# A change to a kernel

A Trainium2 kernel in raw Bass. Each change is traced through the code before it is run; then its result is given, and at the end why.

## The inputs

The reference program's inputs, by name, type and shape:

~~~text
L0_attn_x: float32 [16, 512, 128]
L0_attn_ln1_g: float32 [128]
L0_attn_ln1_b: float32 [128]
L0_attn_WQ: float32 [128, 128]
L0_attn_bQ: float32 [128]
L0_attn_WK: float32 [128, 128]
L0_attn_bK: float32 [128]
L0_attn_WV: float32 [128, 128]
L0_attn_bV: float32 [128]
L0_attn_WO: float32 [128, 128]
L0_attn_bO: float32 [128]
L0_attn_Wg: float32 [128, 128]
L0_attn_bg: float32 [128]
L0_attn_A: float32 [64]
L0_attn_Bw: float32 [128, 64]
L0_attn_Cw: float32 [64, 128]
L0_attn_ln2_g: float32 [128]
L0_attn_ln2_b: float32 [128]
L0_attn_W1: float32 [128, 512]
L0_attn_b1: float32 [512]
L0_attn_W2: float32 [512, 128]
L0_attn_b2: float32 [128]
L0_ffn_norm_weight: float32 [128]
L0_ffn_gate_weight: bfloat16 [8, 128]
L0_ffn_gate_bias: bfloat16 [8]
L0_ffn_mlp1_weight: bfloat16 [8, 256, 128]
L0_ffn_mlp1_bias: bfloat16 [8, 256]
L0_ffn_mlp2_weight: bfloat16 [8, 128, 128]
L0_ffn_mlp2_bias: bfloat16 [8, 128]
~~~

## The kernel

This version passes the check below. Parts that the changes do not touch are left out, as marked.

~~~python
from contextlib import ExitStack
import numpy as np
import concourse.bass as bass
from concourse import mybir
ALU = mybir.AluOpType
ACT = mybir.ActivationFunctionType
AX = mybir.AxisListType
F32 = mybir.dt.float32
BF16 = mybir.dt.bfloat16
B, T, D = 16, 512, 128
P = 128
NT = T // P
H, DH = 16, 8
NPAIR = H // 2
HG = 4
NG = H // HG
NCH = NG * NT
N = 64
DFF = 512
NJ = DFF // P
E, I = 8, 128
VW = 32
NPART = 3
SHIFT = 6 * DH
EPS = 1e-5
LIMIT, ALPHA = 7.0, 1.702
G_LIMIT = float(LIMIT / (1.0 + np.exp(-ALPHA * LIMIT)))
SCALE = float(1.0 / np.sqrt(np.float32(DH)))
NEG = -1e30
TIE = -1e-37
CONSTS = 4
class Signal:
    def __init__(self, sem, per):
        self.sem, self.per = sem, per
def build(nc, a, out):
    with ExitStack() as ctx:
        def sb(name, shape, dt=F32):
            return ctx.enter_context(nc.sbuf_tensor(name, shape, dt))
        def signal(name, per):
            return Signal(ctx.enter_context(nc.semaphore(name)), per)
        ps = ctx.enter_context(nc.psum_tensor("ps", [P, 8, 512], F32))
        def bank(k):
            return ps[:, k, :]
        def bank_t(k):
            return ps[:, k, :].rearrange("p (t d) -> p t d", t=NT)
        def bank_bf2(k):
            return ps[:, k, :].bitcast(BF16)[:, T:]
        def bank_bf(k):
            return ps[:, k, :].bitcast(BF16)[:, 0:T]
# ... lines 50 to 73 left out
        b2st = sb("b2st", [P, P], BF16)
        xl = sb("xl", [P, 2, NT, D])
        stats = sb("stats", [P, NT, 6])
        mv = sb("mv", [P, NT, 2])
# ... lines 78 to 101 left out
        NPT = 4
# ... lines 103 to 149 left out
        ident_set = signal("ident_set", 1)
        masks_set = signal("masks_set", 1)
        weights_in = signal("weights_in", 1)
        experts_in = signal("experts_in", 1)
# ... lines 154 to 156 left out
        consts = signal("consts", 1)
        x_in = signal("x_in", 16)
        xr_in = signal("xr_in", 16)
        xn_copied = signal("xn_copied", 16)
# ... lines 161 to 165 left out
        out_st = signal("out_st", 16)
        stats_ok = signal("stats_ok", 2)
        mv_ok = signal("mv_ok", 1)
        r1_step = signal("r1_step", 2)
        r2_step = signal("r2_step", 4)
        xn_ok = signal("xn_ok", 2)
        xc_ok = signal("xc_ok", 1)
# ... lines 173 to 245 left out
        def apart(eng, b):
            if not isinstance(b, int):
                eng.sem_inc(spare[eng], 1)
        def set_spare(eng, name):
            spare[eng] = ctx.enter_context(nc.semaphore(name))
        def done(signal, batch, count=None):
            value = batch * signal.per + (signal.per if count is None else count)
            if isinstance(value, int) and value <= 0:
                return blank_set.sem, 1
            return signal.sem, value
        x_d = a["x"].rearrange("b (t p) d -> b p t d", p=P)
        o_d = out.rearrange("b (t p) d -> b p t d", p=P)
        def row_of(v):
            return v.rearrange("(o d) -> o d", o=1).broadcast_to([P, v.shape[0]])
        def col_of(v, n=1):
            return v.rearrange("(j p) -> p j", j=n)
        WEIGHTS = [
# ... lines 263 to 266 left out
        LATER_WEIGHTS = [
# ... lines 268 to 275 left out
        EXPERTS = [
# ... lines 277 to 279 left out
        BLANKS = [
# ... lines 281 to 283 left out
        two_ones = float(np.array([0x3F803F80], np.uint32).view(np.float32)[0])
        LATER_BLANKS = [
            (kd[0][:].rearrange("p n t -> p (n t)").bitcast(F32), two_ones), (zrow[:], 0.0), (cp[:], 0.0),
            (qz[0][:], 0.0), (st[:], 0.0),
        ]
        ONES = [(st[N:N + 1], 1.0), *((va[:, i, :, :, DH:DH + 1], 1.0) for i in range(2))]
        ALL_BLANKS = len(BLANKS) + len(LATER_BLANKS)
        N_MASKS = 3 + NPART
        qk_d = nc.dram_tensor("qk_parts", (2, P, 6, T), BF16, kind="Internal").ap()
        nm_d = nc.dram_tensor("minus_maxima", (NPART * H, T), BF16, kind="Internal").ap()
        def at(tensor, b):
            return tensor[b] if isinstance(b, int) else tensor[bass.ds(b, 1)].rearrange("o p t d -> (o p) t d")
        block = ctx.enter_context(nc.Block())
        def schedule(eng, body):
            for b in range(-2, 2):
                body(b, b % 2)
            with eng.Fori(1, B // 2 - 1) as pair:
                body(2 * pair, 0)
                body(2 * pair + 1, 1)
            for b in range(B - 2, B + 1):
                body(b, b % 2)
        def has(b, lo=0):
            return not isinstance(b, int) or lo <= b < B
        def all_set(eng):
            for s, n in ((blank_set, ALL_BLANKS + len(ONES)), (va_set, 1), (ident_set, 2), (weights_in, 16 * len(WEIGHTS)),
                         (later_weights_in, 16 * len(LATER_WEIGHTS)), (consts, CONSTS)):
                eng.wait_ge(s.sem, n)
        def start(b, which):
            return isinstance(b, int) and b == which
        @block.sync
        def _(sp):
            sp.dma_start(xl[:, 0], at(x_d, 0)).then_inc(x_in.sem, 16)
            for dst, src in WEIGHTS:
                sp.dma_start(dst, src).then_inc(weights_in.sem, 16)
            sp.wait_ge(blank_set.sem, len(BLANKS))
            for dst, src in LATER_WEIGHTS:
                sp.dma_start(dst, src, allow_slow_non_contiguous=True).then_inc(later_weights_in.sem, 16)
            def body(b, q):
                if start(b, -2):
                    sp.wait_ge(*done(stats_ok, 0))
                    sp.dma_start(xl[:, 1], at(x_d, 1)).then_inc(x_in.sem, 16)
                elif has(b + 2) and not start(b, -1):
                    sp.wait_ge(*done(xn_ok, b))
                    sp.dma_start(xl[:, q], at(x_d, b + 2)).then_inc(x_in.sem, 16)
                if has(b - 1):
                    sp.wait_ge(*done(ob_ok, b - 1))
                    sp.dma_start(at(o_d, b - 1), ob[:]).then_inc(out_st.sem, 16)
                if has(b):
                    sp.dma_start(xr[:], at(x_d, b)).then_inc(xr_in.sem, 16)
                if start(b, -2):
                    all_set(sp)
                if has(b + 2):
                    sp.wait_ge(*done(stacks_in, b + 1))
                    for n, parts in enumerate((qp, kp)):
                        sp.wait_ge(*done(qklo_ok, b + 2, n + 1))
                        for first, count in ((0, 3), (3, 2), (5, 1)):
                            src = parts[:, 0:count] if n else \
                                parts[:, 3 - count:4 - count].to_broadcast([P, count, T])
                            sp.dma_start(qk_d[n, :, first:first + count], src).then_inc(qk_out.sem, 16)
                    if start(b, -1):
                        sp.wait_ge(stacks_set.sem, 2)
                    sp.wait_ge(*done(sT_ps, b))
                    sp.wait_ge(*done(qk_out, b + 2))
                    for par in range(2):
                        first = 64 * par
                        sp.dma_start(qz[q][first + SHIFT:first + SHIFT + NPART, :, par],
                                     zrow[:].unsqueeze(1).to_broadcast([NPART, NPAIR, T])).then_inc(stacks_in.sem, 16)
                        for n, dst in enumerate((qz[q][first:first + SHIFT, :, par], kd[q][first:first + SHIFT])):
                            src = qk_d[n].rearrange("(p two d) c t -> two (d c) p t", two=2, d=DH)[par]
                            sp.dma_start(dst, src).then_inc(stacks_in.sem, 16)
                if has(b + 1):
                    sp.wait_ge(*done(nmT_ok, b + 1))
                    sp.wait_ge(*done(shift_in, b))
                    sp.dma_start(nm_d, nmT[:]).then_inc(nm_out.sem, 16)
                    sp.wait_ge(*done(nm_out, b + 1))
                    for par in range(2):
                        sp.dma_start(qz[1 - q][64 * par + SHIFT:64 * par + SHIFT + NPART, :, par],
                                     nm_d.rearrange("(r p two) t -> two r p t", r=NPART, two=2)[par]).then_inc(shift_in.sem, 16)
                if has(b + 1):
                    sp.wait_ge(*done(xn_ok, b + 1))
                    sp.wait_ge(*done(x1_ok, b))
                    sp.dma_start(xnr[:], xn[:, 1 - q]).then_inc(xn_copied.sem, 16)
                    sp.wait_ge(*done(xc_ok, b + 1))
                    sp.wait_ge(*done(z_ok, b))
                    sp.dma_start(xcr[:], xc[:, 1 - q]).then_inc(xc_copied.sem, 16)
# ... lines 369 to 371 left out
        def _(pe):
            pe.wait_ge(ident_set.sem, 2)
            pe.wait_ge(experts_in.sem, 16 * len(EXPERTS))
            for k in range(6):
                for c in range(4):
                    if k < 4:
                        src = m1raw[:, 2 * k + c // 2, c % 2, :]
                    else:
                        src = m2raw[:, 4 * (k - 4) + c, :]
                    mm = nc.tensor.transpose(bank_bf(k)[:, P * c:P * (c + 1)], src, identb[:])
                mm.then_inc(expert_ps.sem, 1)
            pe.wait_ge(weights_in.sem, 16 * len(WEIGHTS))
            def score_t(b, q, n):
# ... lines 385 to 388 left out
                if n >= 2:
                    pe.wait_ge(*done(exp_ok, b, n - 1))
                else:
                    pe.wait_ge(*done(hid_ok, b - 1))
                    if isinstance(b, int) and b == 0:
                        for s in (st_ok, qkr_ok, v_ok):
                            pe.wait_ge(*done(s, b + 1))
                w_q = 2 * P if j < NT - 1 else P
                for pr in range(2):
                    p = 2 * g + pr
# ... lines 399 to 402 left out
            def score(b, q, n, pr):
                g, i = n // NT, n % NT
                if n == 0:
                    pe.wait_ge(*done(stacks_in, b))
                    pe.wait_ge(*done(gc_ok, b - 2, E))
                    pe.wait_ge(*done(gpre_ok, b))
                else:
                    pe.wait_ge(*done(mx_ok, b, 2 * n - 1 + pr))
                lo = 0 if i else P
                o = bank(4 + pr).rearrange("p (r k) -> p r k", r=2)
                p = 2 * g + pr
# ... lines 414 to 419 left out
            def values(b, q, n):
                g, j = n // NT, n % NT
                pe.wait_ge(*done(pt_ok, b, n + 1))
                if n == 0:
                    pe.wait_ge(*done(v_ok, b))
                    pe.wait_ge(*done(s_ok, b - 1))
                    if isinstance(b, int) and b == 0:
                        pe.wait_ge(*done(lg_ok, b + 1))
                elif j == 0:
                    pe.wait_ge(*done(ot_ok, b, g))
                w_q = 2 * P if j < NT - 1 else P
                for c in range(HG):
                    mm = nc.tensor.matmul(ps[32 * c:32 * (c + 1), 6, P * j:P * j + w_q], va[:, q, j, HG * g + c, :],
# ... lines 433 to 435 left out
            def turn_out(b, g):
                pe.wait_ge(*done(ot_ok, b, g + 1))
                if g == 0:
                    pe.wait_ge(*done(cb_ok, b - 1))
                else:
                    pe.wait_ge(*done(ao_ok, b, g))
                for t in range(NT):
                    mm = nc.tensor.transpose(bank_t(7)[:, t], ot[:, P * t:P * (t + 1)], ident[:])
                mm.then_inc(ott_ps.sem, 1)
            def turn4(k, src):
                for t in range(NT):
                    mm = nc.tensor.transpose(k[:, P * t:P * (t + 1)], src(t), identb[:] if src(t).dtype == BF16 else ident[:])
                return mm
            def body(b, q):
                main, nxt, nx2 = has(b), has(b + 1), has(b + 2)
                def turn_h0():
                    pe.wait_ge(*done(h0_ok, b + 2))
                    if main:
                        pe.wait_ge(*done(exp_ok, b, NCH))
                    else:
                        for s in (st_ok, qkr_ok, v_ok):
                            pe.wait_ge(*done(s, b + 1))
                    turn4(bank(0), lambda t: h0[:, t]).then_inc(hT_ps.sem, 1)
                def project_qk():
                    pe.wait_ge(*done(hT_ok, b + 2))
                    nc.tensor.matmul(bank(1), wq[:], hT[:], start=True, stop=True).then_inc(q_ps.sem, 1)
                    nc.tensor.matmul(bank(2), wk[:], hT[:], start=True, stop=True).then_inc(k_ps.sem, 1)
                def project_uv():
                    nc.tensor.matmul(bank(0), bw[:], hT[:], start=True, stop=True).then_inc(u_ps.sem, 1)
                    for t in range(NT):
                        mm = nc.tensor.matmul(bank_t(3)[:, t], hT[:, P * t:P * (t + 1)], wv[:], start=True, stop=True)
                    mm.then_inc(v_ps.sem, 1)
                if start(b, -2):
                    pe.wait_ge(expert_sb.sem, 6)
                if nx2 and not main:
                    turn_h0()
                    project_qk()
                    project_uv()
                if start(b, -1):
                    all_set(pe)
                    pe.wait_ge(masks_set.sem, N_MASKS)
                for n in range(NCH + 4):
                    if nxt and n < NCH:
# ... lines 479 to 513 left out
                if nx2:
                    for s in ((nmT_ok, cT_ok) if nxt else ()):
                        pe.wait_ge(*done(s, b + 1))
                    if not main:
                        pe.wait_ge(*done(gpre_ok, b + 1))
                    for t in range(NT):
                        mm = nc.tensor.matmul(bank_t(5)[:, t], hT[:, P * t:P * (t + 1)], wg[:], start=True, stop=True)
                    mm.then_inc(g_ps.sem, 1)
                def up(e):
# ... lines 523 to 526 left out
                    if e == 1:
                        pe.wait_ge(*done(s1_ok, b))
                    elif e >= 2:
                        pe.wait_ge(*done(ga_ok, b, e - 1))
                        pe.wait_ge(*done(gc_ok, b, e - 1))
# ... lines 532 to 534 left out
                def down(e):
                    pe.wait_ge(*done(act_ok, b, e + 1))
                    for t in range(NT):
                        mm = nc.tensor.matmul(bank_t(7)[:, t], act_t[:, e % 3, P * t:P * (t + 1)], m2[:, e], start=False,
                                              stop=e == E - 1, skip_group_check=True)
                    mm.then_inc(down_ps.sem, 1)
                def router():
                    turn4(bank_bf(6), lambda t: nf[:, t]).then_inc(nfT_ps.sem, 1)
                def logits():
                    pe.wait_ge(*done(nfn_ok, b + 2))
                    for t in range(NT):
                        mm = nc.tensor.matmul(bank(6)[:, T // 2 + E * t:T // 2 + E * (t + 1)], nfn[:, P * t:P * (t + 1)], gw[:], start=True, stop=True)
                    mm.then_inc(lg_ps.sem, 1)
                def mlp_up(j):
                    if j == 0:
                        pe.wait_ge(*done(h2T_ok, b))
                    elif j == 1:
                        pe.wait_ge(*done(ga_ok, b, E - 1))
                    elif j == 3:
                        pe.wait_ge(*done(gc_ok, b, E - 1))
                    nc.tensor.matmul(bank((6, 0, 1, 2)[j]), w1[:, P * j:P * (j + 1)], h2T[:], start=True, stop=True).then_inc(w1_ps.sem, 1)
                if main:
# ... lines 557 to 592 left out
                    mm.then_inc(w2_ps.sem, 1)
                elif nx2:
                    pe.wait_ge(later_weights_in.sem, 16 * len(LATER_WEIGHTS))
                    pe.wait_ge(*done(nf_ok, b + 2))
# ... lines 597 to 602 left out
        def _(act):
            for dst, src in EXPERTS:
                act.dma_start(dst, src).then_inc(experts_in.sem, 16)
            for k in range(6):
                act.wait_ge(expert_ps.sem, k + 1)
                dst = m1[:, 2 * k:2 * k + 2].rearrange("p e s i -> p (e s i)") if k < 4 else \
                    m2[:, 4 * (k - 4):4 * (k - 3)].rearrange("p e d -> p (e d)")
                nc.scalar.activation(dst, bank_bf(k), ACT.Copy).then_inc(expert_sb.sem, 1)
            def body(b, q):
                main, nxt, nx2 = has(b), has(b + 1), has(b + 2)
                if has(b - 1):
                    act.wait_ge(*done(z_ok, b - 1))
                    act.wait_ge(*done(w_ok, b - 2))
# ... lines 616 to 622 left out
                def cast_x():
                    act.wait_ge(*done(xn_ok, b + 2))
                    act.wait_ge(*done(xc_copied, b))
                    nc.scalar.activation(xc[:, q], xn[:, q], ACT.Copy).then_inc(xc_ok.sem, 1)
                def norm_h(t):
                    act.wait_ge(*done(r2_step, b + 2))
                    act.wait_ge(*done(hT_ps, b + 1))
                    nc.scalar.activation(h0[:, t], xn[:, q, t], ACT.Copy, scale=r2[:, t:t + 1]).then_inc(h0_ok.sem, 1)
                def hT_in():
                    act.wait_ge(*done(hT_ps, b + 2))
                    act.wait_ge(*done(g_ps, b + 1))
                    nc.scalar.activation(hT[:], bank(0), ACT.Identity, bias=cols["ln1_b"][:], scale=cols["ln1_g"][:]).then_inc(hT_ok.sem, 1)
                def qk_in():
                    act.wait_ge(*done(qk_out, b + 1))
                    for n, (signal_ps, dst, bias) in enumerate(((q_ps, qp, "bQ"), (k_ps, kp, "bK"))):
                        act.wait_ge(*done(signal_ps, b + 2))
                        nc.scalar.activation(dst[:, 0], bank(1 + n), ACT.Identity, bias=cols[bias][:]).then_inc(qkhi_ok.sem, 1)
                if nx2 and not main:
                    cast_x()
                    for t in range(NT):
# ... lines 643 to 649 left out
                for n in range(NCH + 4):
                    if main and n < NCH:
                        act.wait_ge(*done(sT_ps, b, n + 1))
                        if n >= NPT:
                            act.wait_ge(*done(pv_ps, b, n - NPT + 1))
                        else:
                            act.wait_ge(*done(pv_ps, b - 1, NCH - NPT + n + 1))
                        w_q = 2 * P if n % NT < NT - 1 else P
                        src = ps[:, 2 * (n % 2):2 * (n % 2) + 2, :].rearrange("p c (r q) -> p (c r) q", r=2)[:, :, 0:w_q]
                        nc.scalar.activation(pt[:, n % NPT, :, 0:w_q], src, ACT.Exp, scale=SCALE).then_inc(exp_ok.sem, 1)
# ... lines 660 to 684 left out
                def router_in():
                    act.wait_ge(*done(nfT_ps, b + 2))
                    act.wait_ge(*done(nfT_ok, b + 1))
                    act.wait_ge(*done(lg_ps, b + 1))
                    nc.scalar.activation(nfn[:], bank_bf(6), ACT.Copy).then_inc(nfn_ok.sem, 1)
                if main:
# ... lines 691 to 693 left out
                    for e in range(E):
                        act.wait_ge(*done(up_ps, b, e + 1))
                        if e >= 2:
                            act.wait_ge(*done(gc_ok, b, e - 1))
                        else:
                            act.wait_ge(*done(gc_ok, b - 1))
                        act.wait_ge(*(done(act_ok, b, e - 1) if e >= 2 else done(act_ok, b - 1)))
                        nc.scalar.activation(lin[:, e % 2], bank(3 * (e % 2) + 1), ACT.Identity, bias=mbias[:, e, 1:2]).then_inc(lin_ok.sem, 1)
                        nc.scalar.activation(ga[:, e % 2], bank(3 * (e % 2)), ACT.Gelu_apprx_sigmoid, bias=mbias[:, e, 0:1]).then_inc(ga_ok.sem, 1)
# ... lines 703 to 705 left out
                            act.wait_ge(*done(h2T_ps, b))
                            act.wait_ge(*done(w1_ps, b - 1))
                            nc.scalar.activation(h2T[:], bank(6), ACT.Identity, bias=cols["ln2_b"][:], scale=cols["ln2_g"][:]).then_inc(h2T_ok.sem, 1)
                    for j, k in enumerate((6, 0, 1, 2)):
                        act.wait_ge(*done(w1_ps, b, j + 1))
                        if j == 0:
                            act.wait_ge(*done(w2_ps, b - 1))
                        nc.scalar.activation(hid[:, j], bank(k), ACT.Gelu, bias=b1c[:, j:j + 1]).then_inc(hid_ok.sem, 1)
                    act.wait_ge(*done(down_ps, b))
                    act.wait_ge(*done(z_ok, b - 1))
                    nc.scalar.activation(cb[:], bank_t(7), ACT.Copy).then_inc(cb_ok.sem, 1)
                elif nx2:
                    router_in()
            schedule(act, body)
        @block.vector
        def _(dve):
            def finish(b, part):
                if part == 0:
                    dve.wait_ge(*done(zth_ok, b))
                    nc.vector.scalar_tensor_tensor(out=zth[:], in0=zth[:], scalar=1.0, in1=z[:], op0=ALU.add, op1=ALU.mult).then_inc(y_ok.sem, 1)
                else:
                    dve.wait_ge(*done(y_ok, b))
                    dve.wait_ge(*done(s_ok, b))
                    nc.vector.scalar_tensor_tensor(out=sres[:], in0=zth[:], scalar=0.5, in1=sres[:], op0=ALU.mult, op1=ALU.mult).then_inc(w_ok.sem, 1)
            def norm_stats(b, q, tiles):
                if tiles[0] == 0:
                    dve.wait_ge(*done(x_in, b))
                    dve.wait_ge(*done(mv_ok, b - 1))
                for t in tiles:
                    bn = nc.vector.bn_stats(stats[:, t], xl[:, q, t])
                bn.then_inc(stats_ok.sem, 1)
            def norm_moments(b):
                dve.wait_ge(*done(stats_ok, b))
                dve.wait_ge(*done(xn_ok, b - 1))
                apart(dve, b)
                for t in range(NT):
                    bn = nc.vector.bn_aggr(mv[:, t], stats[:, t])
                bn.then_inc(mv_ok.sem, 1)
            def norm_x(b, q, tiles):
                if tiles[0] == 0:
                    dve.wait_ge(*done(r1_step, b))
                    dve.wait_ge(*done(xn_copied, b - 2))
                for t in tiles:
                    ts = nc.vector.tensor_scalar(xn[:, q, t], xl[:, q, t], mv[:, t, 0:1], r1[:, t:t + 1], ALU.subtract, ALU.mult)
                ts.then_inc(xn_ok.sem, 1)
            def squares(b, q, tiles):
                if tiles[0] == 0:
                    dve.wait_ge(*done(xc_ok, b))
                    dve.wait_ge(*done(rs_step, b - 1))
                for t in tiles:
                    tr = nc.vector.tensor_tensor_reduce(junk[:, t], xc[:, q, t], xc[:, q, t], 1.0, 0.0, ALU.mult, ALU.add, sq[:, t:t + 1])
                tr.then_inc(sq_ok.sem, 1)
            def norm_f(b, q, tiles):
                if tiles[0] == 0:
                    dve.wait_ge(*done(rs_step, b))
                    dve.wait_ge(*done(nfT_ps, b - 1))
                for t in tiles:
                    ts = nc.vector.scalar_tensor_tensor(out=nf[:, t], in0=xc[:, q, t], scalar=rs[:, t:t + 1], in1=rows["nw"][:],
                                                        op0=ALU.mult, op1=ALU.mult)
                ts.then_inc(nf_ok.sem, 1)
            def route_rank(b):
                dve.wait_ge(*done(lg_ok, b))
                shape = [P, NT, E, E]
                nc.vector.tensor_tensor(dl[:], lg[:].unsqueeze(2).to_broadcast(shape), lg[:].unsqueeze(3).to_broadcast(shape),
                                        ALU.subtract).then_inc(route.sem, 1)
                nc.vector.tensor_reduce(lmax[:], lg[:], AX.X, ALU.max).then_inc(route.sem, 1)
                dve.wait_ge(*done(route, b, 2))
                nc.vector.tensor_tensor(bt[:], dl[:], tie[:].unsqueeze(1).to_broadcast(shape), ALU.is_gt).then_inc(route.sem, 1)
                nc.vector.tensor_tensor(ld[:], lg[:], lmax[:].unsqueeze(2).to_broadcast([P, NT, E]), ALU.subtract).then_inc(route.sem, 1)
                dve.wait_ge(*done(route, b, 4))
                nc.vector.tensor_reduce(rank[:], bt[:], AX.X, ALU.add).then_inc(route.sem, 1)
            def route_mix(b, part):
                if part == 0:
                    dve.wait_ge(*done(route, b, 5))
                    dve.wait_ge(*done(ex_ok, b))
                    nc.vector.scalar_tensor_tensor(out=exs[:], in0=rank[:], scalar=2.0, in1=ex[:], op0=ALU.is_lt, op1=ALU.mult).then_inc(route.sem, 1)
                    dve.wait_ge(*done(route, b, 6))
                    nc.vector.tensor_reduce(zs[:], exs[:], AX.X, ALU.add).then_inc(route.sem, 1)
                elif part == 1:
                    dve.wait_ge(*done(route, b, 7))
                    nc.vector.reciprocal(zr[:], zs[:]).then_inc(route.sem, 1)
                    dve.wait_ge(*done(route, b, 8))
                    nc.vector.tensor_tensor(cmb[:], exs[:], zr[:].unsqueeze(2).to_broadcast([P, NT, E]), ALU.mult).then_inc(route.sem, 1)
                elif part == 2:
                    dve.wait_ge(*done(route, b, 9))
                    dve.wait_ge(*done(cT_ps, b - 1))
                    nc.vector.tensor_copy(cp[:, :, 0:E], cmb[:]).then_inc(route.sem, 1)
                    dve.wait_ge(*done(route, b, 10))
                    nc.vector.tensor_tensor(cr[:], cmb[:], cp[:, :, 0:E], ALU.subtract).then_inc(route.sem, 1)
                else:
                    dve.wait_ge(*done(route, b, 11))
                    nc.vector.tensor_copy(cp[:, :, E:2 * E], cr[:]).then_inc(route.sem, 1)
                    dve.wait_ge(*done(route, b, 12))
                    nc.vector.tensor_tensor(cp[:, :, 2 * E:3 * E], cr[:], cp[:, :, E:2 * E], ALU.subtract).then_inc(route.sem, 1)
            for dst, value in BLANKS:
                nc.vector.memset(dst, value).then_inc(blank_set.sem, 1)
            norm_stats(0, 0, (0, 1))
            norm_stats(0, 0, (2, 3))
            norm_moments(0)
            for n, (dst, value) in enumerate(LATER_BLANKS):
                nc.vector.memset(dst, value).then_inc(blank_set.sem, 1)
# ... lines 807 to 809 left out
            def later_setup():
                dve.wait_ge(blank_set.sem, ALL_BLANKS)
                dve.wait_ge(va_set.sem, 1)
                for dst, value in ONES:
                    nc.vector.memset(dst, value).then_inc(blank_set.sem, 1)
                dve.wait_ge(later_weights_in.sem, 16 * len(LATER_WEIGHTS))
                nc.vector.tensor_scalar(ncw[0:N, :], cw[0:N, :], -1.0, None, ALU.mult).then_inc(consts.sem, 1)
                nc.vector.tensor_copy(mbias[:, :, 0:1], mb_b[:, :, 0:1]).then_inc(consts.sem, 1)
                nc.vector.tensor_scalar(mbias[:, :, 1:2], mb_b[:, :, 1:2], 1.0, None, ALU.add).then_inc(consts.sem, 1)
                nc.vector.tensor_copy(gbias[:], gbias_b[:]).then_inc(consts.sem, 1)
                all_set(dve)
            def body(b, q):
                main, nxt, nx2 = has(b), has(b + 1), has(b + 2)
                def logits_in():
                    dve.wait_ge(*done(lg_ps, b + 2))
                    dve.wait_ge(*done(route, b + 1))
                    nc.vector.tensor_tensor(lg[:], bank(6)[:, T // 2:T // 2 + NT * E].rearrange("p (t e) -> p t e", e=E),
                                            gbias[:].unsqueeze(1).to_broadcast([P, NT, E]), ALU.add).then_inc(lg_ok.sem, 1)
                def qk_rest():
                    for n, (hi, rest, bias) in enumerate(((qp, qr, "bQ"), (kp, kr, "bK"))):
                        dve.wait_ge(*done(qkhi_ok, b + 2, n + 1))
                        dve.wait_ge(*done(qklo_ok, b + 1, n + 1))
                        nc.vector.scalar_tensor_tensor(out=rest[:], in0=bank(1 + n), scalar=cols[bias][:], in1=hi[:, 0],
                                                       op0=ALU.add, op1=ALU.subtract).then_inc(qkr_ok.sem, 1)
                def v_in():
                    dve.wait_ge(*done(v_ps, b + 2))
                    dve.wait_ge(*done(pv_ps, b))
                    shape = [P, NT, H, DH]
                    nc.vector.tensor_tensor(va[:, q, :, :, 0:DH], bank_t(3).rearrange("p t (h v) -> p t h v", v=DH),
                                            rows["bV"][:].rearrange("p (h v) -> p h v", v=DH).unsqueeze(1).to_broadcast(shape), ALU.add).then_inc(v_ok.sem, 1)
                def recur():
                    dve.wait_ge(*done(u_ps, b + 2))
                    dve.wait_ge(*done(cw_ps, b))
                    nc.vector.tensor_tensor_scan(st[0:N, q], acol[0:N, :].to_broadcast([N, T]), bank(0)[0:N], 0.0, ALU.mult, ALU.add).then_inc(st_ok.sem, 1)
                if nx2 and not main:
                    if not start(b, -2):
                        norm_stats(b + 2, q, (0, 1))
                        norm_stats(b + 2, q, (2, 3))
                        norm_moments(b + 2)
                        norm_x(b + 2, q, (0, 1))
                        norm_x(b + 2, q, (2, 3))
                    squares(b + 2, q, (0, 1))
                    squares(b + 2, q, (2, 3))
                    if start(b, -2):
                        dve.wait_ge(weights_in.sem, 16 * len(WEIGHTS))
                    norm_f(b + 2, q, (0, 1))
                    norm_f(b + 2, q, (2, 3))
                    if start(b, -2):
                        later_setup()
                    qk_rest()
                    recur()
                    v_in()
                for n in range(NCH + 5):
                    g, i = n // NT, n % NT
                    for pr in range(2):
                        step = 2 * n + pr
                        if nxt and n < NCH:
                            lo = 0 if i else P
                            dve.wait_ge(*done(s_ps, b + 1, step + 1))
                            if n == 0:
                                dve.wait_ge(*done(nm_step, b))
                            src = bank(4 + pr).rearrange("p (r k) -> p r k", r=2)[:, :, lo:]
                            h = HG * g + 2 * pr
                            nc.vector.tensor_reduce(mx[:, i, h:h + 2], src, AX.X, ALU.max).then_inc(mx_ok.sem, 1)
                        if has(b - 1) and step in (1, 3):
                            finish(b - 1, step // 2)
                        if nx2 and main:
                            if step in (5, 6):
                                norm_stats(b + 2, q, (0, 1) if step == 5 else (2, 3))
                            if step == 7:
                                norm_moments(b + 2)
                            if step in (12, 13):
                                norm_x(b + 2, q, (0, 1) if step == 12 else (2, 3))
                            if step in (18, 19):
                                squares(b + 2, q, (0, 1) if step == 18 else (2, 3))
                            if step in (26, 28):
                                norm_f(b + 2, q, (0, 1) if step == 26 else (2, 3))
                        if nxt and step in (9, 11, 15, 16):
                            route_mix(b + 1, (9, 11, 15, 16).index(step))
                    if nxt and n == NCH:
                        dve.wait_ge(*done(mx_ok, b + 1))
                        dve.wait_ge(*done(nm_ps, b))
                        nc.vector.tensor_scalar(nm[:, :, 0], mx[:], -1.0, None, ALU.mult).then_inc(nm_step.sem, 1)
                        dve.wait_ge(*done(nm_step, b + 1, 1))
                        nc.vector.scalar_tensor_tensor(out=mr[:], in0=mx[:], scalar=-1.0, in1=nm[:, :, 0], op0=ALU.mult, op1=ALU.subtract).then_inc(nm_step.sem, 1)
                        dve.wait_ge(*done(nm_step, b + 1, 2))
                        nc.vector.tensor_copy(nm[:, :, 1], mr[:]).then_inc(nm_step.sem, 1)
                        dve.wait_ge(*done(nm_step, b + 1, 3))
                        nc.vector.tensor_tensor(nm[:, :, 2], mr[:], nm[:, :, 1], ALU.subtract).then_inc(nm_step.sem, 1)
                    if main and n >= 8 and (n - 8) % NT == 0:
                        g = (n - 8) // NT
                        dve.wait_ge(*done(ott_ps, b, g + 1))
                        if g == 0:
                            dve.wait_ge(*done(aoT_ps, b - 1))
                        o = bank_t(7).rearrange("p t (h v) -> p t h v", v=VW)
                        dve.wait_ge(*done(ao_ok, b, g))
                        nc.vector.reciprocal(rz[:], o[:, :, :, DH]).then_inc(rz_ok.sem, 1)
                        dve.wait_ge(*done(rz_ok, b, g + 1))
                        nc.vector.tensor_tensor(ao[:, :, HG * DH * g:HG * DH * (g + 1)].rearrange("p t (h v) -> p t h v", v=DH),
                                                o[:, :, :, 0:DH], rz[:].unsqueeze(3).to_broadcast([P, NT, HG, DH]), ALU.mult).then_inc(ao_ok.sem, 1)
                if nx2 and main:
                    qk_rest()
                    v_in()
                if nx2 and main:
                    recur()
                if main:
                    dve.wait_ge(*done(cw_ps, b))
                    dve.wait_ge(*done(xn_copied, b))
                    nc.vector.tensor_tensor(s1[:], bank_t(4), xnr[:], ALU.add).then_inc(s1_ok.sem, 1)
                if nx2:
                    dve.wait_ge(*done(g_ps, b + 2))
                    dve.wait_ge(*done(gth_ok, b + 1))
                    nc.vector.tensor_tensor(gpre[:], bank_t(5), rows["bg"][:].unsqueeze(1).to_broadcast([P, NT, D]), ALU.add).then_inc(gpre_ok.sem, 1)
                if main:
                    def clip(e):
                        dve.wait_ge(*done(lin_ok, b, e + 1))
                        nc.vector.tensor_scalar(lin[:, e % 2], lin[:, e % 2], 1.0 - LIMIT, 1.0 + LIMIT, ALU.max, ALU.min).then_inc(clip_ok.sem, 1)
                    def gate(e):
                        dve.wait_ge(*done(ga_ok, b, e + 1))
                        dve.wait_ge(*(done(act_ok, b, e - 1) if e >= 2 else done(act_ok, b - 1)))
                        nc.vector.scalar_tensor_tensor(out=gc[:, e % 2], in0=ga[:, e % 2], scalar=G_LIMIT, in1=bank(3 * (e % 2) + 2),
                                                       op0=ALU.min, op1=ALU.mult).then_inc(gc_ok.sem, 1)
                    clip(0)
                    for e in range(E):
                        gate(e)
                        if e == 0:
                            dve.wait_ge(*done(wo_ps, b))
                            dve.wait_ge(*done(gth_ok, b))
                            dve.wait_ge(*done(x1b_ok, b - 1))
                            dve.wait_ge(*done(h2_ok, b - 1))
                            nc.vector.scalar_tensor_tensor(out=x1[:], in0=gth[:, q], scalar=1.0, in1=bank_t(6), op0=ALU.add, op1=ALU.mult).then_inc(t1_ok.sem, 1)
                        if e == 1:
                            dve.wait_ge(*done(x1_ok, b))
                            for t in range(NT):
                                bn = nc.vector.bn_stats(st2[:, t], x1[:, t])
                            bn.then_inc(st2_ok.sem, 1)
                        dve.wait_ge(*done(gc_ok, b, e + 1))
                        dve.wait_ge(*(done(down_ps, b, e - 2) if e >= 3 else done(down_ps, b - 1)))
                        dve.wait_ge(*done(clip_ok, b, e + 1))
                        nc.vector.tensor_tensor(act_t[:, e % 3], lin[:, e % 2], gc[:, e % 2], ALU.mult).then_inc(act_ok.sem, 1)
                        if e < E - 1:
                            clip(e + 1)
                        if e == 0:
                            dve.wait_ge(*done(t1_ok, b))
                            dve.wait_ge(*done(s1_ok, b))
                            nc.vector.scalar_tensor_tensor(out=x1[:], in0=x1[:], scalar=0.5, in1=s1[:], op0=ALU.mult, op1=ALU.add).then_inc(x1_ok.sem, 1)
                        if e == 1:
                            dve.wait_ge(*done(st2_ok, b))
                            apart(dve, b)
                            for t in range(NT):
                                bn = nc.vector.bn_aggr(mv2[:, t], st2[:, t])
                            bn.then_inc(mv2_ok.sem, 1)
                        if nx2 and e == 4:
                            logits_in()
                elif nx2:
                    logits_in()
                if nx2:
                    dve.wait_ge(*done(nfn_ok, b + 2))
                    nc.vector.tensor_copy(nfT[:, q], nfn[:]).then_inc(nfT_ok.sem, 1)
                    if start(b, -2):
                        dve.wait_ge(masks_set.sem, N_MASKS)
                    route_rank(b + 2)
                if main:
                    dve.wait_ge(*done(cb_ok, b))
                    dve.wait_ge(*done(xc_copied, b))
                    nc.vector.tensor_tensor(z[:], xcr[:], cb[:], ALU.add).then_inc(z_ok.sem, 1)
                if main:
                    dve.wait_ge(*done(w2_ps, b))
                    dve.wait_ge(*done(x1b_ok, b))
                    dve.wait_ge(*done(ob_ok, b - 1))
                    nc.vector.tensor_tensor(sres[:], bank_t(6), x1b[:], ALU.add).then_inc(s_ok.sem, 1)
            set_spare(dve, "dve_waited")
            schedule(dve, body)
        @block.gpsimd
        def _(pool):
            pool.wait_ge(blank_set.sem, len(BLANKS))
            for m in (ident, identb):
                nc.gpsimd.affine_select(out=m[:], in_=m[:], compare_op=ALU.not_equal, fill=1.0, base=0, pattern=[[-1, P]],
                                        channel_multiplier=1).then_inc(ident_set.sem, 1)
            def masks():
                nc.gpsimd.affine_select(out=mask[:, :, 0:P], in_=mask[:, :, 0:P], compare_op=ALU.is_ge, fill=NEG, base=-1, pattern=[[0, 2], [1, P]],
                                        channel_multiplier=-1).then_inc(masks_set.sem, 1)
                nc.gpsimd.affine_select(out=mask[:, :, P:], in_=mask[:, :, P:], compare_op=ALU.is_ge, fill=NEG, base=0, pattern=[[0, 2], [-1, P]],
                                        channel_multiplier=1).then_inc(masks_set.sem, 1)
                nc.gpsimd.affine_select(out=tie[:], in_=tie[:], compare_op=ALU.is_ge, fill=TIE, base=0, pattern=[[-1, E], [1, E]],
                                        channel_multiplier=0).then_inc(masks_set.sem, 1)
                for c in range(NPART):
                    if c:
                        pool.wait_ge(masks_set.sem, 3 + c)
                    nc.gpsimd.affine_select(out=sel[:], in_=sel[:], compare_op=ALU.not_equal, fill=1.0, base=-E * c, pattern=[[-1, E], [0, P]],
                                            channel_multiplier=1).then_inc(masks_set.sem, 1)
            def inv_root(dst, tmp, src, scale, step, b, first, free):
                for s, sb_, c in free:
                    pool.wait_ge(*done(s, sb_, c))
                apart(pool, b)
                nc.gpsimd.tensor_scalar(tmp, src, scale, EPS, ALU.mult, ALU.add).then_inc(step.sem, 1)
                pool.wait_ge(*done(step, b, first + 1))
                nc.gpsimd.tensor_tensor(dst, tmp, half[:], ALU.pow).then_inc(step.sem, 1)
            def body(b, q):
                main, nxt, nx2 = has(b), has(b + 1), has(b + 2)
                for n in range(NCH + 1):
                    if main and n < NCH:
                        s = n % NPT
                        pool.wait_ge(*done(exp_ok, b, n + 1))
                        apart(pool, b)
                        sel1 = nc.gpsimd.affine_select(out=pt[:, s, :, 0:P], in_=pt[:, s, :, 0:P], compare_op=ALU.is_ge, fill=0.0, base=0,
                                                       pattern=[[0, HG], [1, P]], channel_multiplier=-1)
                        if n % NT < NT - 1:
                            sel1 = nc.gpsimd.affine_select(out=pt[:, s, :, P:], in_=pt[:, s, :, P:], compare_op=ALU.is_ge, fill=0.0, base=-1,
                                                           pattern=[[0, HG], [-1, P]], channel_multiplier=1)
                        sel1.then_inc(pt_ok.sem, 1)
                    if n == 1 and has(b - 1):
                        pool.wait_ge(*done(w_ok, b - 1))
                        pool.wait_ge(*done(xr_in, b - 1))
                        pool.wait_ge(*done(out_st, b - 2))
                        nc.gpsimd.tensor_tensor(ob[:], sres[:], xr[:], ALU.add).then_inc(ob_ok.sem, 1)
                    if nx2 and n == 4:
                        pool.wait_ge(*done(mv_ok, b + 2))
                        inv_root(r1[:], r1t[:], mv[:, :, 1], 1.0, r1_step, b + 2, 0, ((xn_ok, b + 1, None),))
                    if nx2 and n == 6:
                        pool.wait_ge(*done(r1_step, b + 2))
                        nc.gpsimd.tensor_tensor(vv[:], mv[:, :, 1], r1[:], ALU.mult).then_inc(r2_step.sem, 1)
                        pool.wait_ge(*done(r2_step, b + 2, 1))
                        nc.gpsimd.tensor_tensor(vt[:], vv[:], r1[:], ALU.mult).then_inc(r2_step.sem, 1)
                        pool.wait_ge(*done(r2_step, b + 2, 2))
                        inv_root(r2[:], v2t[:], vt[:], 1.0, r2_step, b + 2, 2, ((h0_ok, b + 1, None),))
                    if start(b, -2) and n == 10:
                        masks()
                        nc.gpsimd.memset(va[:], 0.0).then_inc(va_set.sem, 1)
                    if start(b, -1) and n == NCH:
                        nc.gpsimd.memset(kd[1][:].rearrange("p n t -> p (n t)").bitcast(F32), two_ones).then_inc(stacks_set.sem, 1)
                        nc.gpsimd.memset(qz[1][:], 0.0).then_inc(stacks_set.sem, 1)
                    if nx2 and n == 10:
                        pool.wait_ge(*done(sq_ok, b + 2))
                        inv_root(rs[:], sqm[:], sq[:], 1.0 / D, rs_step, b + 2, 0, ((nf_ok, b + 1, None),))
                if nx2:
                    for n, (parts, rest) in enumerate(((qp, qr), (kp, kr))):
                        pool.wait_ge(*done(qkr_ok, b + 2, n + 1))
                        apart(pool, b)
                        nc.gpsimd.tensor_scalar(parts[:, 1], rest[:], 1.0, 0.0, ALU.mult, ALU.add).then_inc(qkmid_ok.sem, 1)
                        pool.wait_ge(*done(qkmid_ok, b + 2, n + 1))
                        nc.gpsimd.tensor_tensor(parts[:, 2], rest[:], parts[:, 1], ALU.subtract).then_inc(qklo_ok.sem, 1)
                if main:
                    pool.wait_ge(*done(mv2_ok, b))
                    inv_root(r3[:], r3t[:], mv2[:, :, 1], 1.0, r3_step, b, 0, ((h2_ok, b - 1, None),))
                    pool.wait_ge(*done(r3_step, b))
                    pool.wait_ge(*done(h2T_ps, b - 1))
                    apart(pool, b)
                    for t in range(NT):
                        ts = nc.gpsimd.tensor_scalar(h2[:, t], x1[:, t], mv2[:, t, 0:1], r3[:, t:t + 1], ALU.subtract, ALU.mult)
                    ts.then_inc(h2_ok.sem, 1)
                    pool.wait_ge(*done(s_ok, b - 1))
                    nc.gpsimd.tensor_tensor(x1b[:], x1[:], rows["b2"][:].unsqueeze(1).to_broadcast([P, NT, D]), ALU.add).then_inc(x1b_ok.sem, 1)
# ... lines 1063 to 1065 left out
_NAMES = {
# ... lines 1067 to 1074 left out
def kernel(**inputs):
    import concourse.bacc as bacc
    from concourse.bass_utils import run_bass_kernel_spmd as run
    nc = bacc.Bacc("TRN2", target_bir_lowering=False, num_devices=1)
    arrays, args = {}, {}
    for short, name in _NAMES.items():
        v = np.ascontiguousarray(inputs[name])
        arrays[name] = v
        args[short] = nc.dram_tensor(name, v.shape, mybir.dt.from_np(v.dtype), kind="ExternalInput").ap()
    out = nc.dram_tensor("out", (B, T, D), F32, kind="ExternalOutput").ap()
    build(nc, args, out)
    return run(nc, [arrays], core_ids=[0]).results[0]["out"]
~~~

## The check

Each version is built for the chip and then run in the instruction-level simulator with its race detector on. The run must end, and the outputs must be finite and agree with the reference within bounds. A version can fail by a data race, a semaphore race, a deadlock, NaN or inf, wrong values, a read of memory that it has not written, or a refusal by the build. The simulator fills memory that was never written with NaN and refuses most reads of bytes that still belong to an earlier tile.

## Change 1, to the kernel above

~~~diff
--- before.py
+++ after.py
@@ -315,14 +315,13 @@
             sp.dma_start(xl[:, 0], at(x_d, 0)).then_inc(x_in.sem, 16)
             for dst, src in WEIGHTS:
                 sp.dma_start(dst, src).then_inc(weights_in.sem, 16)
+            sp.wait_ge(*done(stats_ok, 0))
+            sp.dma_start(xl[:, 1], at(x_d, 1)).then_inc(x_in.sem, 16)
             sp.wait_ge(blank_set.sem, len(BLANKS))
             for dst, src in LATER_WEIGHTS:
                 sp.dma_start(dst, src, allow_slow_non_contiguous=True).then_inc(later_weights_in.sem, 16)
             def body(b, q):
-                if start(b, -2):
-                    sp.wait_ge(*done(stats_ok, 0))
-                    sp.dma_start(xl[:, 1], at(x_d, 1)).then_inc(x_in.sem, 16)
-                elif has(b + 2) and not start(b, -1):
+                if has(b + 2) and not start(b, -2) and not start(b, -1):
                     sp.wait_ge(*done(xn_ok, b))
                     sp.dma_start(xl[:, q], at(x_d, b + 2)).then_inc(x_in.sem, 16)
                 if has(b - 1):
@@ -737,6 +736,7 @@
             def norm_moments(b):
                 dve.wait_ge(*done(stats_ok, b))
                 dve.wait_ge(*done(xn_ok, b - 1))
+                dve.wait_ge(*done(r2_step, b - 1, 1))
                 apart(dve, b)
                 for t in range(NT):
                     bn = nc.vector.bn_aggr(mv[:, t], stats[:, t])
@@ -842,20 +842,23 @@
                     dve.wait_ge(*done(cw_ps, b))
                     nc.vector.tensor_tensor_scan(st[0:N, q], acol[0:N, :].to_broadcast([N, T]), bank(0)[0:N], 0.0, ALU.mult, ALU.add).then_inc(st_ok.sem, 1)
                 if nx2 and not main:
-                    if not start(b, -2):
-                        norm_stats(b + 2, q, (0, 1))
-                        norm_stats(b + 2, q, (2, 3))
-                        norm_moments(b + 2)
+                    if start(b, -1):
                         norm_x(b + 2, q, (0, 1))
                         norm_x(b + 2, q, (2, 3))
                     squares(b + 2, q, (0, 1))
                     squares(b + 2, q, (2, 3))
                     if start(b, -2):
+                        norm_stats(1, 1, (0, 1))
+                        norm_stats(1, 1, (2, 3))
+                        norm_moments(1)
                         dve.wait_ge(weights_in.sem, 16 * len(WEIGHTS))
                     norm_f(b + 2, q, (0, 1))
                     norm_f(b + 2, q, (2, 3))
                     if start(b, -2):
                         later_setup()
+                    else:
+                        dve.wait_ge(masks_set.sem, N_MASKS)
+                        route_rank(0)
                     qk_rest()
                     recur()
                     v_in()
@@ -872,7 +875,7 @@
                             h = HG * g + 2 * pr
                             nc.vector.tensor_reduce(mx[:, i, h:h + 2], src, AX.X, ALU.max).then_inc(mx_ok.sem, 1)
                         if has(b - 1) and step in (1, 3):
-                            finish(b - 1, step // 2)
+                            finish(b - 1, (1, 3).index(step))
                         if nx2 and main:
                             if step in (5, 6):
                                 norm_stats(b + 2, q, (0, 1) if step == 5 else (2, 3))
@@ -882,8 +885,8 @@
                                 norm_x(b + 2, q, (0, 1) if step == 12 else (2, 3))
                             if step in (18, 19):
                                 squares(b + 2, q, (0, 1) if step == 18 else (2, 3))
-                            if step in (26, 28):
-                                norm_f(b + 2, q, (0, 1) if step == 26 else (2, 3))
+                            if step in (27, 29):
+                                norm_f(b + 2, q, (0, 1) if step == 27 else (2, 3))
                         if nxt and step in (9, 11, 15, 16):
                             route_mix(b + 1, (9, 11, 15, 16).index(step))
                     if nxt and n == NCH:
@@ -966,9 +969,8 @@
                 if nx2:
                     dve.wait_ge(*done(nfn_ok, b + 2))
                     nc.vector.tensor_copy(nfT[:, q], nfn[:]).then_inc(nfT_ok.sem, 1)
-                    if start(b, -2):
-                        dve.wait_ge(masks_set.sem, N_MASKS)
-                    route_rank(b + 2)
+                    if not start(b, -2):
+                        route_rank(b + 2)
                 if main:
                     dve.wait_ge(*done(cb_ok, b))
                     dve.wait_ge(*done(xc_copied, b))
@@ -1018,7 +1020,7 @@
                             sel1 = nc.gpsimd.affine_select(out=pt[:, s, :, P:], in_=pt[:, s, :, P:], compare_op=ALU.is_ge, fill=0.0, base=-1,
                                                            pattern=[[0, HG], [-1, P]], channel_multiplier=1)
                         sel1.then_inc(pt_ok.sem, 1)
-                    if n == 1 and has(b - 1):
+                    if n == 2 and has(b - 1):
                         pool.wait_ge(*done(w_ok, b - 1))
                         pool.wait_ge(*done(xr_in, b - 1))
                         pool.wait_ge(*done(out_st, b - 2))
~~~

### Trace

1. The diff, hunk by hunk.
 - Sync queue: the load of `xl[:, 1]` (waits `stats_ok`, increments `x_in`) moves out of body −2 to before the `blank_set` wait and LATER_WEIGHTS. The `elif` becomes an `if` that excludes −2 and −1.
 - `norm_moments` gains a wait `done(r2_step, b - 1, 1)`. It writes `mv`.
 - Vector prefix: stats and moments of batch 1 move into body −2, after `squares(0)`. `norm_x(1)` stays in −1. `route_rank(0)` moves to body −1, after `norm_f(1)`, with the masks wait.
 - `finish` index: `step // 2` becomes `(1, 3).index(step)`.
 - `norm_f` moves from steps 26, 28 to 27, 29.
 - The tail `route_rank(b + 2)` is skipped for −2.
 - Pool: the `ob` add moves from n==1 to n==2.

2. Can the early load on the sync queue hang? `done(stats_ok, 0)` is 0*2+2 = 2. Vector does the BLANKS memsets, then `norm_stats(0, 0, ...)`, which needs `x_in` ≥ 16 from the very first load, and `mv_ok` batch −1, which falls back to `blank_set` ≥ 1. Neither needs LATER_WEIGHTS, so the sync queue passes and goes on to its `blank_set` wait.

3. Can two loads share `x_in` in flight? The Trainium skill's DMA page warns that mixed completions of two DMAs can fill one count. Load 1 is issued after `stats_ok` ≥ 2, so after load 0 reached 16. Load 2 is issued in body 0, and the sync queue has by then passed `done(qklo_ok, 1, n + 1)` in body −1, which derives from batch 1's data and so from `x_in` ≥ 32. At each issue the previous load is complete. The new `if` issues nothing at −2 and −1, so no load is doubled. `xl[:, 1]` has no earlier user.

4. `norm_stats(1, 1, ...)` in body −2 writes `stats`, last read by `bn_aggr` of batch 0. The wait `done(mv_ok, 0)` = 1 covers that read. `stats_ok` goes 2 to 4, and `norm_moments(1)` waits 4.

5. `norm_moments(1)` overwrites the single-buffered `mv`. Its batch 0 readers are:
 - pool `inv_root(r1...)`, which reads `mv[:, :, 1]`;
 - `norm_x(0)` on vector;
 - pool `vv = mv * r1`.
 The first two are covered by `xn_ok` ≥ 2, since `norm_x` itself waits `r1_step`. The third is a real hazard now that the write is earlier. The new wait is (1−1)*4+1 = 1, and the first increment of `r2_step` is attached to the `vv` instruction, so that read is closed too.

6. Does that wait hang? Pool reaches n==6 of body −2 needing only `mv_ok` 1 and `r1_step` 2, with the free waits falling back to `blank_set`. It needs nothing that vector issues after `norm_moments(1)`. For batch 0 the value is −3, hence the fallback. In a middle trip, b = 6 at step 7, the wait is 7*4+1 = 29. Pool does that at n==6 of body 5, whose exps belong to batch 5, before vector's body-6 work is needed. The last use, batch 15 in body 13, waits 57 from body 12. Every case refers to earlier work.

7. `norm_x(1)` in body −1 waits `r1_step` ≥ 4. Pool produces this at body −1, n==4, after `mv_ok` ≥ 2. Pool leaves body −2 once `qkr_ok` of batch 0 arrives, and vector issues `qk_rest()` in body −2 after the moments. `inv_root` for `r1` there waits `xn_ok` batch 0. The chain is acyclic. The read of the new `mv` is ordered through `mv_ok` to pool to `r1_step`. `norm_x(0)` must be among the setup lines 807 to 809, which are left out. Vector's old body −2 also started with `squares(0)`, so its place is unchanged.

8. `squares(1)` waits `xc_ok` of batch 1 from scalar's `cast_x()` in body −1, and `rs_step` of batch 0, which comes from pool in body −2. `norm_f(1)` waits `rs_step` of batch 1 from pool at n==10 of body −1. Pool is not blocked before it, since `main` is false there and its n==4 and n==6 waits are met: `h0_ok` of batch 0 comes from scalar in body −2.

9. `route_rank(0)` in body −1 needs `lg_ok` = 1. `logits_in()` in the `elif nx2` arm of body −2 gives it. Masks come from pool body −2, n==10. The route counts run dl, lmax, bt, ld, rank = 1..5, and then `route_mix(0)` at steps 9, 11, 15, 16 of body −1 takes 6..13. `logits_in` of batch 1 waits the full `route` of batch 0 at the end of −1, after those steps, and the tail `route_rank(1)` follows it. `lg`, `dl` and `rank` are therefore not overwritten early, and no batch is ranked twice or missed: 0 in the prefix, 1 in the tail of −1, 2 in the tail of 0.

10. Who consumes `ld` of batch 0? `ex_ok` is incremented on an engine whose `ex` line is left out. If scalar waited for `route` at the end of body −2, vector could not reach `route_rank(0)`. The printed tail there is `elif nx2: router_in()`, which has no such wait. A wait at the head of scalar's body −1, before `cast_x()`, would close a cycle through `xc_ok` of batch 1, because `squares(1)` now comes before `route_rank(0)`. Lines 616 to 622, ahead of the definitions, are left out and could hold it. A wait inside the n loop is harmless, as `route_rank(0)` is before vector's loop. The printed lines do not show which, so this stays an open risk.

11. Could `route_rank(0)` delay `qk_rest(1)` into a cycle? It waits only for `lg_ok` and masks, both from body −2, plus its own `route` counts. Its same-engine reads are guarded by `done(route, b, 2)` and `(…, 4)`.

12. `finish`: step 1 gives 0 and step 3 gives 1, by either formula.

13. `norm_f` at 27 and 29: the loop runs n to 20, steps to 41, so both are reached. `tiles[0] == 0` still carries the waits at the first call. `nf` is freed by `nfT_ps`, as before. Pool's `rs` wait on `nf_ok` concerns the previous batch.

14. `ob` at n==2: pool now first needs `exp_ok(b, 3)`. The sync queue blocks on `ob_ok(b-1)` at the head of body b. The scores of batch b use `stacks_in(b)` and `shift_in(b)`, issued in bodies b−2 and b−1, and the maxima of b+1 use `stacks_in(b+1)` from body b−1. Nothing needed for three exps is behind that block. `sres` is next written after `done(ob_ok, b - 1)`, and `xr` is refilled by the sync queue after its `ob_ok` wait. At b = 16 `main` is false but n==2 still runs, so the last output is stored.

15. Weighing: no printed line gives a race, a stale value or an illegal operand. The riskiest new access is `bn_aggr` of batch 1 over `mv` while pool computes `vv` of batch 0, and `dve.wait_ge(*done(r2_step, b - 1, 1))` closes it. The remaining danger is a hang around the hidden `ex` wait of step 10. The forecast is a pass, with deadlock as the main alternative.

Verdict before the run: it passes the check (chance of passing: 66 in 100).

### Result

The version passed the check.

## Why change 1 passed

A near version failed with a data race:

~~~text
RaceCondition: Single-core race (core 0)
WRITE(mv) without proper synchronization with prior op READ(mv) which is Pool instruction #10, but this WRITE is only synchronized with Pool instructions through #9.
Prior Instruction I-6769 :  PL TensorTensor wait:S[r1_step]>=2 out=[dt.float32@vv_set:[[4, 128], [1, 4]]] in=[dt.float32@mv_set+1:[[8, 128], [2, 4]], dt.float32@r1_set:[[4, 128], [1, 4]]] op=AluOpType.mult  update:S[r2_step]++1
Current Instruction I-4799 : DVE BNStatsAggregate wait:S[xn_ok]>=2 out=[dt.float32@mv_set:[[8, 128], [1, 2]]] in=[dt.float32@stats_set:[[24, 128], [1, 6]]] 
~~~

From that version to this one:

~~~diff
--- before.py
+++ after.py
@@ -737,4 +737,5 @@
                 dve.wait_ge(*done(stats_ok, b))
                 dve.wait_ge(*done(xn_ok, b - 1))
+                dve.wait_ge(*done(r2_step, b - 1, 1))
                 apart(dve, b)
                 for t in range(NT):
~~~

The riskiest access is `bn_aggr(mv[:, t], stats[:, t])` of batch 1. `mv` has one buffer, and the change puts `norm_moments(1)` in body −2, after `squares(0)` and the two `norm_stats(1, 1, ...)` calls. Pool still has to read batch 0's variance in `nc.gpsimd.tensor_tensor(vv[:], mv[:, :, 1], r1[:], ALU.mult)`.

Besides the wait on the vector engine's own `stats_ok`, the near version had only `dve.wait_ge(*done(xn_ok, b - 1))`, which is `xn_ok` ≥ 2. That covers `norm_x(0)` and, through `r1_step`, Pool's `inv_root` for `r1`. It says nothing of `vv`. The message says exactly this: the write to `mv` waits `S[xn_ok]>=2`, is ordered with Pool only through #9, and Pool's #10, the multiply into `vv_set`, reads `mv`.

The added `dve.wait_ge(*done(r2_step, b - 1, 1))` is `r2_step` ≥ 1 for batch 1. The `vv` multiply itself makes that first increment, so the read has finished. Pool reaches it without anything from batch 1, so the wait closes no cycle.

In the kernel before the change `norm_moments(1)` came in body −1, after `norm_f(0)` had waited for `rs_step` of batch 0. Pool makes that at n == 10, after `vv` at n == 6. The later batches keep that protection.

The deciding rule comes from code and message: an overwrite of what another engine reads needs a wait that covers that engine's last read.

On a chip. No chip run of this version is shown, and a pass in the simulator leaves that open.

The trace in hindsight. The forecast was right. Step 5 decided it: it lists the three readers of batch 0's `mv`, finds that `xn_ok` ≥ 2 leaves `vv` open, and closes it with `r2_step` ≥ 1. Step 6's values −3, 29 and 57 recount correctly, and so does step 13's last step, 41. 

Step 10 left open a scalar wait in left-out lines that could have closed a cycle through `xc_ok`. The pass shows that this build and run had no such hang. Step 7 placed `norm_x(0)` in left-out lines by inference; the near message's satisfied `xn_ok` ≥ 2 fits that.

To carry over. When the write of a single-buffered tile is moved ahead of other waits, list every reader of the old contents on every engine, and find for each a wait that still comes before the write. A wait on one reader's result does not cover a second reader issued later on another queue.
